# A change to a kernel

A Trainium2 kernel in Tile. Each change is traced through the code before it is run; then its result is given, and at the end why.

## The inputs

From the reference program:

~~~python
kernel_name = 'mk_conv_seq_d2_conv_nchw512_ba0c9a'
def setup_inputs(seed: int = 0):
    np.random.seed(seed)
    _w = jnp.asarray
    def _rec_inputs():
        import jax
        import jax.numpy as jnp
        _gk = jax.random.key(seed)
        x = -0.0003929 + 0.9999 * jax.random.normal(jax.random.fold_in(_gk, 1), (8, 512, 64, 64), jnp.float32)
        return x
    x = _rec_inputs()
    def _L0_conv_setup():
        import jax, jax.numpy as jnp
        import numpy as np
        B, C, H, W = (8, 512, 64, 64)
        K = 8
        def conv1x1(x, w, b):
            return jnp.einsum('bchw,oc->bohw', x, w) + b[None, :, None, None]
        def maxpool2x2(x):
            b, c, h, w = x.shape
            return x.reshape(b, c, h // 2, 2, w // 2, 2).max(axis=(3, 5))
        key = jax.random.key(seed)
        ks = jax.random.split(key, 9)
        Cqk, Cv = (C // K, C // 2)
        sc = lambda fan_in: 1.0 / np.sqrt(fan_in)
        return {'x': jax.random.normal(ks[0], (B, C, H, W), jnp.float32), 'Wf': jax.random.normal(ks[1], (Cqk, C), jnp.float32) * sc(C), 'bf': jnp.zeros((Cqk,), jnp.float32), 'Wg': jax.random.normal(ks[2], (Cqk, C), jnp.float32) * sc(C), 'bg': jnp.zeros((Cqk,), jnp.float32), 'Wh': jax.random.normal(ks[3], (Cv, C), jnp.float32) * sc(C), 'bh': jnp.zeros((Cv,), jnp.float32), 'Wv': jax.random.normal(ks[4], (C, Cv), jnp.float32) * sc(Cv), 'bv': jnp.zeros((C,), jnp.float32), 'gamma': jnp.float32(0.5)}
    _L0_conv_all = _L0_conv_setup()
    _L0_conv_in = {k: v for k, v in _L0_conv_all.items() if k in ('Wf', 'bf', 'Wg', 'bg', 'Wh', 'bh', 'Wv', 'bv', 'gamma', )}
    del _L0_conv_all
    def _L1_conv_setup():
        import jax, jax.numpy as jnp
        import numpy as np
        PARAM = 10.0
        EPS = 1e-10
        def delu(x):
            return PARAM * jax.nn.relu(x) + jnp.exp(PARAM * jnp.minimum(x, 0.0))
        key = jax.random.key(seed)
        ks = jax.random.split(key, 8)
        B, C, H, W = (8, 512, 64, 64)
        d = C // 8
        x = jax.random.normal(ks[0], (B, C, H, W), dtype=jnp.float32)
        wq = jax.random.normal(ks[1], (d, C), dtype=jnp.float32) * 0.02
        bq = jnp.zeros((d,), dtype=jnp.float32)
        wk = jax.random.normal(ks[2], (d, C), dtype=jnp.float32) * 0.02
        bk = jnp.zeros((d,), dtype=jnp.float32)
        wv = jax.random.normal(ks[3], (C, C), dtype=jnp.float32) * 0.02
        bv = jnp.zeros((C,), dtype=jnp.float32)
        gamma = jnp.zeros((1,), dtype=jnp.float32) + 0.5
        return {'x': x, 'wq': wq, 'bq': bq, 'wk': wk, 'bk': bk, 'wv': wv, 'bv': bv, 'gamma': gamma}
    _L1_conv_all = _L1_conv_setup()
    _L1_conv_in = {k: v for k, v in _L1_conv_all.items() if k in ('wq', 'bq', 'wk', 'bk', 'wv', 'bv', 'gamma', )}
    del _L1_conv_all
    return {
        "x": x,
        "L0_conv_Wf": _L0_conv_in["Wf"],
        "L0_conv_bf": _L0_conv_in["bf"],
        "L0_conv_Wg": _L0_conv_in["Wg"],
        "L0_conv_bg": _L0_conv_in["bg"],
        "L0_conv_Wh": _L0_conv_in["Wh"],
        "L0_conv_bh": _L0_conv_in["bh"],
        "L0_conv_Wv": _L0_conv_in["Wv"],
        "L0_conv_bv": _L0_conv_in["bv"],
        "L0_conv_gamma": _L0_conv_in["gamma"],
        "L1_conv_wq": _L1_conv_in["wq"],
        "L1_conv_bq": _L1_conv_in["bq"],
        "L1_conv_wk": _L1_conv_in["wk"],
        "L1_conv_bk": _L1_conv_in["bk"],
        "L1_conv_wv": _L1_conv_in["wv"],
        "L1_conv_bv": _L1_conv_in["bv"],
        "L1_conv_gamma": _L1_conv_in["gamma"],
    }
~~~

## The kernel

This version passes the check below. Parts that the changes do not touch are left out, as marked.

~~~python
from contextlib import ExitStack
import concourse.bass as bass
import concourse.tile as tile
from concourse import mybir
from concourse._compat import with_exitstack
from concourse.masks import make_identity
F32 = mybir.dt.float32
U16 = mybir.dt.uint16
AF = mybir.ActivationFunctionType
ALU = mybir.AluOpType
AX = mybir.AxisListType
PARAM = 10.0
EPS = 1e-10
P = 128
QP = 32
CH = 512
SAFE = 1e27
@with_exitstack
def tile_two_attention_blocks(
    ctx: ExitStack,
    tc: tile.TileContext,
    x: bass.AP,
# ... lines 23 to 39 left out
):
    nc = tc.nc
    B, C, H, W = x.shape
    N = H * W
    D = WfT.shape[1]
    CV = WhT.shape[1]
    KT = C // P
    VT = CV // P
    NCHUNK = N // CH
    M = N // 4
    MT = M // P
    NT = CH // P
    TOTAL = B * NCHUNK
    HN = CH // 2
# ... lines 54 to 56 left out
    const = ctx.enter_context(tc.tile_pool(name="const", bufs=1))
    w_fg = const.tile([P, KT, 2 * D], F32, name="w_fg")
    nc.scalar.dma_start(out=w_fg[:, :, 0:D], in_=WfT.rearrange("(k p) o -> p k o", p=P))
    nc.scalar.dma_start(out=w_fg[:, :, D : 2 * D], in_=WgT.rearrange("(k p) o -> p k o", p=P))
    w_h = const.tile([P, KT, CV], F32, name="w_h")
    nc.scalar.dma_start(out=w_h, in_=WhT.rearrange("(k p) o -> p k o", p=P))
    b_fg = const.tile([P, 1], F32, name="b_fg")
    nc.scalar.dma_start(out=b_fg[0:D], in_=bf.rearrange("(p o) -> p o", o=1))
    nc.scalar.dma_start(out=b_fg[D : 2 * D], in_=bg.rearrange("(p o) -> p o", o=1))
    b_h = const.tile([P, VT], F32, name="b_h")
    nc.scalar.dma_start(out=b_h, in_=bh.rearrange("(k p) -> p k", p=P))
    w_v = const.tile([P, VT, C], F32, name="w_v")
    b_v0 = const.tile([P, KT], F32, name="b_v0")
    g0 = const.tile([P, 1], F32, name="g0")
    w_kqk = const.tile([P, KT, 3 * D], F32, name="w_kqk")
    b_kq = const.tile([P, 2], F32, name="b_kq")
    b_v1 = const.tile([P, C], F32, name="b_v1")
    g1 = const.tile([P, 1], F32, name="g1")
    ident = const.tile([P, P], F32, name="ident")
    make_identity(nc, ident)
    two = const.tile([P, D], F32, name="two")
    nc.gpsimd.tensor_tensor(two, ident[:, 0:D], ident[:, D : 2 * D], ALU.add)
    ones = const.tile([P, P], F32, name="ones")
    nc.gpsimd.memset(ones, 1.0)
    kk = const.tile([P, CH], F32, name="kk")
    kb = const.tile([P, P], F32, name="kb")
    nc.gpsimd.memset(kb, 0.0)
    gb_v0 = const.tile([P, KT], F32, name="gb_v0")
    b10_kq = const.tile([P, 2], F32, name="b10_kq")
    def winograd_weights(name, a11, a12, a21, a22, shape):
        t = const.tile([P, 4] + shape, F32, name=name)
        s1, s2, s3, s4 = (t[:, i] for i in range(4))
        def form():
            nc.vector.tensor_tensor(s1, a21, a22, ALU.add)
            nc.vector.tensor_tensor(s2, s1, a11, ALU.subtract)
            nc.vector.tensor_tensor(s3, a11, a21, ALU.subtract)
            nc.vector.tensor_tensor(s4, a12, s2, ALU.subtract)
        return {1: a11, 2: a12, 3: s4, 4: a22, 5: s1, 6: s2, 7: s3}, form
# ... lines 95 to 117 left out
    def prepare_late():
        nc.vector.tensor_scalar(gb_v0, b_v0, g0, None, ALU.mult)
        nc.vector.tensor_scalar(w_v, w_v, g0, None, ALU.mult)
        form_w_v7()
        nc.vector.tensor_scalar(b10_kq, b_kq, PARAM, None, ALU.mult)
        nc.vector.tensor_scalar(b_v1, b_v1, g1, None, ALU.mult)
    chk = const.tile([P, 2, TOTAL], F32, name="chk")
    def half(e):
        return slice(e * D, (e + 1) * D)
    def run(ctx, general):
        xa = ctx.enter_context(tc.tile_pool(name="xa", bufs=1))
        xb = ctx.enter_context(tc.tile_pool(name="xb", bufs=1))
        yc = ctx.enter_context(tc.tile_pool(name="yc", bufs=2))
        image = ctx.enter_context(tc.tile_pool(name="image", bufs=2))
        fpool = ctx.enter_context(tc.tile_pool(name="fpool", bufs=9))
        qpool = ctx.enter_context(tc.tile_pool(name="qpool", bufs=5))
        work1 = ctx.enter_context(tc.tile_pool(name="work1", bufs=1))
        work = ctx.enter_context(tc.tile_pool(name="work", bufs=2))
        temp = ctx.enter_context(tc.tile_pool(name="temp", bufs=7))
        turned = ctx.enter_context(tc.tile_pool(name="turned", bufs=1))
        small = ctx.enter_context(tc.tile_pool(name="small", bufs=4))
        rows = ctx.enter_context(tc.tile_pool(name="rows", bufs=2, space=bass.MemoryType.DRAM))
        psum = ctx.enter_context(tc.tile_pool(name="psum", bufs=8, space=bass.MemoryType.PSUM))
        def bank(name):
            return psum.tile([P, CH], F32, tag="m", name=name)
        def scratch(name):
            return temp.tile([P, CH], F32, tag="t", name=name)
        def blocks(name, tag):
            return work1.tile([P, 4, HN], F32, tag=tag, name=name)
        LEAD = NCHUNK + 1
        x_a, x_b = {}, {}
        def load_a(a):
            b, j = divmod(a, NCHUNK)
            if a == LEAD - 2:
                x_a[a] = xb.tile([P, KT, CH], F32, tag="xb", name=f"xa_{a}")
            elif a < LEAD - 2 and a % 3 < 2:
                if a == 0:
                    x_a["early"] = work1.tile([P, 2, KT, CH], F32, tag="E", name="x_early")
                x_a[a] = x_a["early"][:, a % 3]
            else:
                x_a[a] = xa.tile([P, KT, CH], F32, tag="xa", name=f"xa_{a}")
            if a == 0:
                for k in range(KT):
                    nc.sync.dma_start(out=x_a[a][:, k, :], in_=xr[b, :, k, bass.ts(j, CH)])
            else:
                if a == 1:
                    nc.gpsimd.tensor_copy(x_a[a][0:1, 0, 0:1], w_fg[0:1, 0, 2 * D - 1 : 2 * D])
                nc.sync.dma_start(out=x_a[a], in_=xr[b, :, :, bass.ts(j, CH)])
        def waits(s):
            return TOTAL - NCHUNK <= s < TOTAL - 1
        def load_b(s):
            b, j = divmod(s, NCHUNK)
            if waits(s - 1) and s % 2:
                x_b[s] = xa.tile([P, KT, CH], F32, tag="xa", name=f"xb_{s}")
            else:
                x_b[s] = xb.tile([P, KT, CH], F32, tag="xb", name=f"xb_{s}")
            nc.sync.dma_start(out=x_b[s], in_=xr[b, :, :, bass.ts(j, CH)])
        st = {}
        fgs, fs, vps = {}, {}, {}
        th, hs, es, sums, totals, rq, rtots, te, os_, to = ({} for _ in range(10))
        pxs, x_last, stored, late = [], {}, {}, {}
        kTs, xTs, pks, qq, halves, turned_halves = ({} for _ in range(6))
        def pool(dst, src):
            nc.vector.tensor_reduce(
                dst.rearrange("p (a b) -> p a b", b=W // 2),
                src.rearrange("p (a r b c) -> p a b r c", r=2, b=W // 2, c=2),
                AX.XY, ALU.max,
            )
        def image_of(a):
            b, j = divmod(a, NCHUNK)
            if j == 0 and b not in st:
                st[b] = {
                    "g": image.tile([P, MT // 2, P], F32, tag="g", name=f"g_{b}"),
                    "vT": image.tile([P, MT, CV], F32, tag="vT", name=f"vT_{b}"),
                    "ks": image.tile([P, NCHUNK], F32, tag="ks", name=f"ks_{b}"),
                    "G": image.tile([P, C], F32, tag="G", name=f"G_{b}"),
                }
            return st[b]
        def a_fg(a, at, t, t_f):
            j = a % NCHUNK
            def product():
                fg = fgs[a] = bank(f"fg_{a}")
                for k in range(KT):
                    nc.tensor.matmul(
                        fg, w_fg[:, k, :], x_a[a][:, k, :], start=(k == 0), stop=(k == KT - 1)
                    )
            def out_g():
                gp = work1.tile([P, P], F32, tag="gp", name=f"gp_{a}")
                pool(gp[D : 2 * D, :], fgs[a][D : 2 * D, :])
                nc.vector.tensor_scalar(
                    image_of(a)["g"][half(j % 2), j // 2, :], gp[D : 2 * D, :], b_fg[D : 2 * D],
                    None, ALU.add,
                )
            def out_f():
                fg = fgs[a]
                f = fs[a] = fpool.tile([P, CH], F32, tag="f", name=f"f_{a}")
                for e in range(2):
                    nc.scalar.activation(f[half(e)], fg[0:D], AF.Identity, bias=b_fg[0:D])
            at(t, product)
            at(t_f, out_f)
            at(t + 3.5, out_g)
        def a_h(a, at, t_sums, t, t_out_3, t_pool):
            hk = KT // 2
            def sums_of_x():
                b11, b12, b21, b22 = (
                    x_a[a][:, bass.ts(i, hk), bass.ts(j, HN)] for i in range(2) for j in range(2)
                )
                ta, tb = blocks(f"tha_{a}", "T2"), blocks(f"thb_{a}", "T3")
                t1, t2, t3, t4 = (u[:, bass.ts(i, hk), :] for u in (ta, tb) for i in range(2))
                nc.gpsimd.tensor_tensor(t1, b12, b11, ALU.subtract)
                nc.gpsimd.tensor_tensor(t2, b22, t1, ALU.subtract)
                nc.gpsimd.tensor_tensor(t3, b22, b12, ALU.subtract)
                nc.gpsimd.tensor_tensor(t4, t2, b21, ALU.subtract)
                th[a] = {1: b11, 2: b21, 3: b22, 4: t4, 5: t1, 6: t2, 7: t3}
            m = {}
            def product(i):
                m[i] = bank(f"H{i}_{a}")[:, 0:HN]
                for k in range(hk):
                    nc.tensor.matmul(
                        m[i], w_h7[i][:, k, :], th[a][i][:, k, :], start=(k == 0), stop=(k == hk - 1)
                    )
            def copy_1():
                u = m["m1"] = scratch(f"h1_{a}")
                nc.scalar.copy(u[:, 0:HN], m[1])
            def out_1():
                h = hs[a] = blocks(f"h_{a}", "T4").rearrange("p (v j) n -> p v (j n)", v=VT)
                nc.vector.tensor_tensor(h[:, 0, 0:HN], m["m1"][:, 0:HN], m[2], ALU.add)
            def out_2():
                h, u, w = hs[a], m["m1"], scratch(f"h2_{a}")
                u2, u3 = u[:, HN:CH], w[:, 0:HN]
                nc.vector.tensor_tensor(u2, u[:, 0:HN], m[6], ALU.add)
                nc.vector.tensor_tensor(h[:, 0, HN:CH], u2, m[5], ALU.add)
                nc.vector.tensor_tensor(h[:, 0, HN:CH], h[:, 0, HN:CH], m[3], ALU.add)
                m["u2"], m["u3"] = u2, u3
            def out_3():
                h, u2, u3 = hs[a], m["u2"], m["u3"]
                nc.vector.tensor_tensor(u3, u2, m[7], ALU.add)
                nc.vector.tensor_tensor(h[:, 1, HN:CH], u3, m[5], ALU.add)
                nc.vector.tensor_tensor(h[:, 1, 0:HN], u3, m[4], ALU.subtract)
            def out_pool():
                vp = vps[a] = work1.tile([P, VT, P], F32, tag="vp", name=f"vp_{a}")
                for v in range(VT):
                    pool(vp[:, v, :], hs[a][:, v, :])
            at(t_sums, sums_of_x)
            for i, n in ((1, 0), (2, 2), (3, 3), (6, 5), (5, 6), (7, 7), (4, 8)):
                at(t + 0.86 * n, product, i)
            at(t + 2.0, copy_1)
            at(t + 4.45, out_1)
            at(t + 6.1, out_2)
            at(t_out_3, out_3)
            at(t_pool, out_pool)
        def bias_v(a):
            for v in range(VT):
                vp = vps[a][:, v, :]
                nc.scalar.activation(vp, vp, AF.Identity, bias=b_h[:, v : v + 1])
        def split_v(a):
            w = work1.tile([P, 2, CH], U16, tag="w0", name=f"wv_{a}").rearrange("p h n -> p (h n)")
            w = halves["v", a] = w[:, 0 : 2 * CV]
            w = w.rearrange("p (h v n) -> p h v n", h=2, v=VT)
            nc.scalar.copy(w, vps[a].bitcast(U16).rearrange("p v (n h) -> p h v n", h=2))
        def turn_v(a):
            u = work1.tile([P, 2 * NT, P], U16, tag="u0", name=f"uv_{a}")[:, 0 : 2 * VT, :]
            turned_halves["v", a] = u
            nc.sync.dma_start_transpose(out=u, in_=halves["v", a])
        def join_v(a):
            b, j = divmod(a, NCHUNK)
            v = st[b]["vT"][:, j, :].bitcast(U16).rearrange("p (v c h) -> p h v c", v=VT, h=2)
            nc.scalar.copy(v, turned_halves["v", a].rearrange("p (h v) c -> p h v c", h=2))
        def a_turn(a):
            b, j = divmod(a, NCHUNK)
            vT = bank(f"pvT_{a}")
            for v in range(VT):
                nc.tensor.transpose(vT[:, bass.ts(v, P)], vps[a][:, v, :], ident)
            nc.scalar.copy(st[b]["vT"][:, j, :], vT[:, 0:CV])
        def sums_of_v(b):
# ... lines 293 to 296 left out
            s1, s2, s3, s4 = (
                work1.tile([P, hm, P], F32, tag=f"S{i}", name=f"S{i}_{b}") for i in range(1, 5)
# ... lines 299 to 304 left out
        def weigh(s, i):
            g = st[s // NCHUNK]["g"]
            sc = [bank(f"s_{s}_{i}_{e}") for e in range(2)]
            for e in range(2):
                nc.tensor.matmul(sc[e], g[half(e), i, :], fs[s][half(e), :], start=True, stop=True)
            if i == 0:
                es[s] = work1.tile([P, MT, CH], F32, tag="E", name=f"E_{s}")
            for e in range(2):
                nc.scalar.activation(es[s][:, 2 * i + e, :], sc[e], AF.Exp)
        def weigh_general(s, t):
            g = st[s // NCHUNK]["g"]
            sc = [bank(f"s_{s}_{t}_{e}") for e in range(2)]
            for e in range(2):
                nc.tensor.matmul(
                    sc[e], fs[s][half(e), bass.ts(t, P)], g[half(e), :, :], start=True, stop=True
                )
            nmaxs = []
            for e in range(2):
                nmaxs.append(small.tile([P, 1], F32, tag="nmax", name=f"nmax_{s}_{t}_{e}"))
                nc.vector.tensor_reduce(nmaxs[e], sc[e], AX.X, ALU.max, negate=True)
            nc.vector.tensor_tensor(nmaxs[0], nmaxs[0], nmaxs[1], ALU.min)
            if t == 0:
                es[s] = work1.tile([P, MT, CH], F32, tag="E", name=f"E_{s}")
            for e in range(2):
                p = scratch(f"p_{s}_{t}_{e}")
                nc.scalar.activation(p, sc[e], AF.Exp, bias=nmaxs[0])
                tr = bank(f"tr_{s}_{t}_{e}").rearrange("p (i n) -> p i n", n=P)
                for i in range(MT // 2):
                    nc.tensor.transpose(tr[:, i, :], p[:, bass.ts(i, P)], ident)
                for i in range(MT // 2):
                    nc.vector.tensor_copy(es[s][:, 2 * i + e, bass.ts(t, P)], tr[:, i, :])
        def weigh_two(s, i):
            (weigh_general if general else weigh)(s, i)
            (weigh_general if general else weigh)(s, i + 1)
        def sum_of_e(s, m):
            if m == 2:
                r = sums[s] = work1.tile([P, 2, CH], F32, tag="r", name=f"r_{s}")
                nc.vector.tensor_tensor(r, es[s][:, 0:2, :], es[s][:, 2:4, :], ALU.add)
            elif m < MT:
                nc.vector.tensor_tensor(sums[s], sums[s], es[s][:, m : m + 2, :], ALU.add)
            else:
                r = sums[s]
                nc.vector.tensor_tensor(r[:, 0, :], r[:, 0, :], r[:, 1, :], ALU.add)
        def by_quarters(s):
            return 1 < s < TOTAL - NCHUNK
        def total(s):
            if not by_quarters(s):
                totals[s] = bank(f"tot_{s}")
                nc.tensor.matmul(totals[s], ones, sums[s][:, 0, :], start=True, stop=True)
                return
            pt = totals[s] = bank(f"tot_{s}")[:, 0:P]
            for i in range(NT):
                nc.tensor.matmul(
                    pt[bass.ts(i, QP), :], ones[:, 0:QP], sums[s][:, 0, bass.ts(i, P)],
                    start=True, stop=True,
                )
        def invert(s):
            if by_quarters(s):
                rq[s] = work1.tile([P, P], F32, tag="rq", name=f"rq_{s}")
            else:
                rq[s] = rtots[s] = bank(f"rtot_{s}") if s else scratch(f"rtot_{s}")
            nc.vector.reciprocal(rq[s], totals[s])
        def spread_inverses(s):
            d = rows.tile([NT, P], F32, tag="rd", name=f"rd_{s}")
            nc.sync.dma_start(out=d, in_=rq[s][0:P:QP, :])
            u = rtots[s] = scratch(f"rb_{s}")
            nc.sync.dma_start(out=u, in_=d.rearrange("(o i) n -> o (i n)", o=1).to_broadcast([P, CH]))
        def keep_inverses(s):
            u, rtots[s] = rtots[s], bank(f"rtot_{s}")
            nc.scalar.copy(rtots[s], u)
        def look(s):
            pt = totals[s]
            nc.scalar.activation(pt, pt, AF.Copy, accum_out=chk[:, 0, s : s + 1])
            nc.scalar.activation(pt, rq[s], AF.Copy, accum_out=chk[:, 1, s : s + 1])
        def block(s, i, j):
            return es[s][:, bass.ts(i, MT // 2), bass.ts(j, HN)]
        def normalize_block(s, i, j):
            b = block(s, i, j)
            r = rtots[s][:, bass.ts(j, HN)].unsqueeze(1).to_broadcast([P, MT // 2, HN])
            nc.vector.tensor_tensor(b, b, r, ALU.mult)
        def sums_of_e(s, i):
            if i == 1:
                te[s] = {1: block(s, 0, 0), 2: block(s, 1, 0), 3: block(s, 1, 1)}
                te[s][5] = blocks(f"T1_{s}", "T1")
                nc.vector.tensor_tensor(te[s][5], block(s, 0, 1), block(s, 0, 0), ALU.subtract)
            elif i == 2:
                te[s][6] = blocks(f"T2_{s}", "T2")
                nc.vector.tensor_tensor(te[s][6], block(s, 1, 1), te[s][5], ALU.subtract)
            elif i == 3:
                te[s][7] = blocks(f"T3_{s}", "T3")
                nc.vector.tensor_tensor(te[s][7], block(s, 1, 1), block(s, 0, 1), ALU.subtract)
            else:
                te[s][4] = blocks(f"T4_{s}", "T4")
                nc.vector.tensor_tensor(te[s][4], te[s][6], block(s, 1, 0), ALU.subtract)
        def attend(s, at, ts):
            v7, hm, m = st[s // NCHUNK]["v7"], MT // 2, {}
            def product(i):
                m[i] = bank(f"M{i}_{s}")[:, 0:HN]
                for k in range(hm):
                    nc.tensor.matmul(
                        m[i], v7[i][:, k, :], te[s][i][:, k, :], start=(k == 0), stop=(k == hm - 1)
                    )
                if i == 1:
                    m["m1"] = scratch(f"m1_{s}")
                    nc.scalar.copy(m["m1"][:, 0:HN], m[1])
            def out_2():
                o = os_[s] = work1.tile([P, VT, CH], F32, tag="o", name=f"o_{s}")
                nc.vector.tensor_tensor(o[:, 0, 0:HN], m["m1"][:, 0:HN], m[2], ALU.add)
            def out_6():
                m["u3"] = scratch(f"u3_{s}")
                m["u2"] = m["m1"][:, HN:CH]
                nc.vector.tensor_tensor(m["u2"], m["m1"][:, 0:HN], m[6], ALU.add)
            def out_5():
                o = os_[s]
                nc.vector.tensor_tensor(o[:, 0, HN:CH], m["u2"], m[5], ALU.add)
                nc.vector.tensor_tensor(o[:, 0, HN:CH], o[:, 0, HN:CH], m[3], ALU.add)
                to[s] = blocks(f"to_{s}", "T1")
                nc.vector.tensor_tensor(to[s][:, 0], o[:, 0, HN:CH], o[:, 0, 0:HN], ALU.subtract)
            def out_7():
                o, u3 = os_[s], m["u3"][:, 0:HN]
                nc.vector.tensor_tensor(u3, m["u2"], m[7], ALU.add)
                nc.vector.tensor_tensor(o[:, 1, HN:CH], u3, m[5], ALU.add)
            def out_4():
                o, u3 = os_[s], m["u3"][:, 0:HN]
                nc.vector.tensor_tensor(o[:, 1, 0:HN], u3, m[4], ALU.subtract)
                nc.vector.tensor_tensor(to[s][:, 1], o[:, 1, HN:CH], to[s][:, 0], ALU.subtract)
                nc.vector.tensor_tensor(to[s][:, 2], o[:, 1, HN:CH], o[:, 0, HN:CH], ALU.subtract)
                nc.vector.tensor_tensor(to[s][:, 3], to[s][:, 1], o[:, 1, 0:HN], ALU.subtract)
            outs = {2: out_2, 6: out_6, 5: out_5, 7: out_7, 4: out_4}
            for i, (t, t_out) in ts.items():
                at(t, product, i)
                if i in outs:
                    at(t_out, outs[i])
        def project(s, at, t, t_store):
            m = {}
            def of_x(i, j):
                return x_b[s][:, 2 * i : 2 * i + 2, bass.ts(j, HN)]
            def product(i):
                o, u = os_[s], to[s]
                b = {
                    1: o[:, 0, 0:HN], 2: o[:, 1, 0:HN], 3: o[:, 1, HN:CH],
                    4: u[:, 3], 5: u[:, 0], 6: u[:, 1], 7: u[:, 2],
                }[i]
                more = i in (6, 5, 3)
                if not more:
                    m[i] = bank(f"N{i}_{s}").rearrange("p (k n) -> p k n", k=2)
                a = m[1] if more else m[i]
                for k in range(2):
                    nc.tensor.matmul(
                        a[:, k, :], w_v7[i][:, bass.ts(k, P)], b, start=not more and k == 0,
                        stop=True, skip_group_check=more or k > 0,
                    )
            def evict(ij):
                u = scratch(f"n{ij[0]}{ij[1]}_{s}").rearrange("p (k n) -> p k n", k=2)
                for k in range(2):
                    c = 2 * ij[0] + k
                    nc.scalar.activation(
                        u[:, k, :], m[1][:, k, :], AF.Identity, bias=gb_v0[:, c : c + 1]
                    )
                nc.gpsimd.tensor_tensor(of_x(*ij), of_x(*ij), u, ALU.add)
            def add(ij, i, op):
                nc.vector.tensor_tensor(of_x(*ij), of_x(*ij), m[i], op)
            def add_rest():
                for k in range(2):
                    x = x_b[s][:, k, HN:CH]
                    nc.vector.scalar_tensor_tensor(
                        x, m[1][:, k, :], gb_v0[:, k : k + 1], x, ALU.add, ALU.add
                    )
            def store():
                b, j = divmod(s, NCHUNK)
                nc.sync.dma_start(out=outr[b, :, :, bass.ts(j, CH)], in_=x_b[s])
# ... lines 476 to 487 left out
        def features(s):
            e = s % 2
            pk = bank(f"pk_{s}")
            for i in range(KT):
                nc.tensor.matmul(
                    pk, w_kqk[:, i, e * D : (e + 2) * D], x_b[s][:, i, :],
                    start=(i == 0), stop=(i == KT - 1),
                )
            pks[s] = pk
        def features_exp(s):
            e, pk = s % 2, pks[s]
            ex, r = pks[s] = scratch(f"e_{s}"), scratch(f"r_{s}")
            nc.scalar.activation(ex, pk, AF.Exp, bias=b10_kq[:, e : e + 1], scale=PARAM)
            nc.scalar.activation(r, pk, AF.Relu, bias=b10_kq[:, e : e + 1], scale=PARAM)
        def features_sum(s):
            b, j = divmod(s, NCHUNK)
            ex, r = pks[s]
            if j % 2 == 0:
                qq[s // 2] = qpool.tile([P, CH], F32, tag="qq", name=f"qq_{s // 2}")
            nc.vector.scalar_tensor_tensor(
                kk, ex, 1.0, r, ALU.min, ALU.add, accum_out=st[b]["ks"][:, j : j + 1]
            )
        def copy_q(s):
            q = half(1 - s % 2)
            nc.scalar.copy(qq[s // 2][q, :], kk[q, :])
        def split_k(s):
            k = half(s % 2)
            w = halves["k", s] = work1.tile([P, 2, CH], U16, tag="w2", name=f"wk_{s}")
            nc.scalar.copy(w[k], kk[k].bitcast(U16).rearrange("p (n h) -> p h n", h=2))
        def turn_k_halves(s):
            u = work1.tile([P, 2 * NT, P], U16, tag="u2", name=f"uk_{s}")
            u = u.rearrange("p i c -> p (i c)")[:, 0 : 2 * NT * D]
            u = turned_halves["k", s] = u.rearrange("p (i c) -> p i c", c=D)
            w = halves["k", s][half(s % 2)]
            nc.sync.dma_start_transpose(out=u, in_=w.rearrange("p h n -> p (h n)"))
        def join_k(s):
            kT = kTs[s] = work.tile([P, NT, D], F32, tag="kT", name=f"kT_{s}")
            nc.gpsimd.tensor_copy(
                kT.bitcast(U16).rearrange("p t (c h) -> p h t c", h=2),
                turned_halves["k", s].rearrange("p (h t) c -> p h t c", h=2),
            )
        def split_x(s, k):
            w = halves[s, k] = work1.tile([P, 2, CH], U16, tag=f"w{k}", name=f"w_{s}_{k}")
            nc.scalar.copy(w, x_b[s][:, k, :].bitcast(U16).rearrange("p (n h) -> p h n", h=2))
        def turn_halves(s, k):
            u = turned_halves[s, k] = work1.tile(
                [P, 2 * NT, P], U16, tag=f"u{k}", name=f"u_{s}_{k}"
            )
            nc.sync.dma_start_transpose(out=u, in_=halves[s, k].rearrange("p h n -> p (h n)"))
        def join_x(s, k):
            if s not in xTs:
                xTs[s] = turned.tile([P, NT, C], F32, tag="xT", name=f"xT_{s}")
            v = xTs[s].bitcast(U16).rearrange("p t (k c h) -> p k h t c", k=KT, h=2)
            u = turned_halves[s, k].rearrange("p (h t) c -> p h t c", h=2)
            nc.scalar.copy(v[:, k], u)
        def turn_x(s):
            pxs[:] = [bank(f"px_{s}_{t}") for t in range(NT)]
            for t in range(NT):
                for k in range(KT):
                    nc.tensor.transpose(pxs[t][:, bass.ts(k, P)], x_b[s][:, k, bass.ts(t, P)], ident)
        def copy_x(s):
            xTs[s] = turned.tile([P, NT, C], F32, tag="xT", name=f"xT_{s}")
            for t in range(NT):
                if t < NT // 2:
                    nc.vector.tensor_copy(xTs[s][:, t, :], pxs[t])
                else:
                    nc.scalar.copy(xTs[s][:, t, :], pxs[t])
        def turn_k(s):
            pt = bank(f"pkT_{s}").rearrange("p (t n) -> p t n", n=P)
            for t in range(NT):
                nc.tensor.transpose(pt[:, t, :], kk[:, bass.ts(t, P)], ident)
            kTs[s] = work.tile([P, NT, D], F32, tag="kT", name=f"kT_{s}")
            nc.scalar.copy(kTs[s], pt[:, :, half(s % 2)])
# ... lines 561 to 563 left out
            def product():
                pg = m["pg"] = bank(f"pg_{s}")
                for t in range(NT):
                    nc.tensor.matmul(
                        pg[half(t % 2), :], kTs[s][:, t, :], xTs[s][:, t, :],
                        start=(t < 2), stop=(t >= NT - 2),
                    )
            def out():
                if j == 0:
                    nc.vector.tensor_copy(G, m["pg"])
                else:
                    nc.vector.tensor_tensor(G, G, m["pg"], ALU.add)
            at(t, product)
            at(t_out, out)
        def load_wv1(b):
            if b < B - 1:
                w = yc.tile([P, KT, C], F32, tag="y", name=f"w_v1_{b}")
            else:
                w = image.tile([P, KT, C], F32, tag="vT", name=f"w_v1_{b}")
            st[b]["w_v1"] = w
            nc.sync.dma_start(out=w, in_=wv1r)
        def start_kb(b):
            s = st[b]
            kp = small.tile([P, 1], F32, tag="kp", name=f"kp_{b}")
# ... lines 588 to 590 left out
            kx = small.tile([P, 1], F32, tag="kx", name=f"kx_{b}")
            nc.vector.tensor_copy(kx[0:D], kp[D : 2 * D])
            nc.vector.tensor_copy(kx[D : 2 * D], kp[0:D])
            ksum = s["ksum"] = image.tile([P, 1], F32, tag="ksum", name=f"ksum_{b}")
# ... lines 595 to 599 left out
        def turn_G(b, at, t):
            s = st[b]
            def product():
                pt = bank(f"pGT_{b}").rearrange("p (k d) -> p k d", d=P)[:, :, 0:D]
                for k in range(KT):
                    nc.tensor.matmul(
                        pt[:, k, :], s["G"][:, bass.ts(k, P)], two, start=True, stop=True
                    )
                gT = s["gT"] = work1.tile([P, KT, D], F32, tag="gT", name=f"gT_{b}")
                nc.scalar.mul(gT, pt, g1)
            at(t, product)
        def make_KV(b, at, t, t_out):
            s = st[b]
            hc = C // 2
            def product():
                pkv = s["pkv"] = bank(f"pkv_{b}")
                for k in range(KT):
                    for h in range(2):
                        nc.tensor.matmul(
                            pkv[half(h), 0:hc], s["gT"][:, k, :], s["w_v1"][:, k, bass.ts(h, hc)],
                            start=(k == 0), stop=(k == KT - 1),
                        )
            def out():
                kv = s["kv"] = work1.tile([P, C], F32, tag="kv", name=f"kv_{b}")
                for h in range(2):
                    c = bass.ts(h, hc)
                    nc.vector.scalar_tensor_tensor(
                        kv[half(h), c], b_v1[half(h), c], s["ksum"][half(h)], s["pkv"][half(h), 0:hc],
                        ALU.mult, ALU.add,
                    )
                nc.gpsimd.tensor_copy(kv[half(1), 0:hc], kv[half(0), 0:hc])
                nc.vector.tensor_copy(kv[half(0), hc:C], kv[half(1), hc:C])
            at(t, product)
            at(t_out, out)
        def normalize(pair, at, t, t_invert, t_out):
            m = {}
            def product():
                pd = m["pd"] = bank(f"pd_{pair}")[:, 0:P]
                for i in range(NT):
                    nc.tensor.matmul(
                        pd[bass.ts(i, QP), :], kb[:, D - QP // 2 : D + QP // 2],
                        qq[pair][:, bass.ts(i, P)], start=True, stop=True,
                    )
            def inversion():
                rd = work1.tile([P, P], F32, tag="rq", name=f"rq_pd_{pair}")
                nc.vector.reciprocal(rd, m["pd"])
                d = rows.tile([2 * NT, P], F32, tag="rn", name=f"rn_{pair}_row")
                nc.sync.dma_start(out=d, in_=rd[0 : P : QP // 2, :])
                rn = m["rn"] = scratch(f"rn_{pair}")
                for e in range(2):
                    row = d.rearrange("(i e) n -> e i n", e=2)[e : e + 1]
                    nc.sync.dma_start(
                        out=rn[half(e)].rearrange("p (i n) -> p i n", n=P),
                        in_=row.to_broadcast([D, NT, P]),
                    )
            def out():
                nc.vector.tensor_tensor(qq[pair], qq[pair], m["rn"], ALU.mult)
# ... lines 657 to 659 left out
        def finish(pair, ks, at, t, t_out):
            b, jp = divmod(pair, NCHUNK // 2)
            m = {}
            def product():
                kv = st[b]["kv"]
                y = m["y"] = yc.tile([P, 2, 2, CH], F32, tag="y", name=f"y_{pair}_{ks[0]}")
                for i, k in enumerate(ks):
                    for e in range(2):
                        pa = bank(f"pa_{pair}_{k}_{e}")
                        hf = half(1 - e)
                        nc.tensor.matmul(
                            pa, kv[hf, bass.ts(k, P)], qq[pair][hf, :], start=True, stop=True
                        )
                        nc.scalar.copy(y[:, i, e, :], pa)
            def out():
                nc.gpsimd.dma_start(
                    out=outr[b, :, ks[0] : ks[0] + 2, bass.ts(jp, 2 * CH)],
                    in_=m["y"].rearrange("p k e n -> p k (e n)"), accum_op=ALU.add,
                )
            at(t, product)
            if t_out is None:
                late["out"] = out
            else:
                at(t_out, out)
        def place(s, *tiles):
            b, j = divmod(s, NCHUNK)
            x_last[s] = []
            for t in tiles:
                k, n = len(x_last[s]), t.shape[1]
                nc.sync.dma_start(out=t, in_=outr[b, :, k : k + n, bass.ts(j, CH)])
                stored.setdefault(s, []).append((t, k, n))
                x_last[s] += [t[:, i, :] for i in range(n)]
        def place_first(s):
            place(s, *(fpool.tile([P, 1, CH], F32, tag="f", name=f"x1_{s}_{k}") for k in range(KT)))
        def place_small(s, tag):
            place(s, *(
                work1.tile([P, 1, CH], F32, tag=f"{tag}{k}", name=f"x1_{s}_{k}") for k in range(KT)
            ))
        def place_half(s, *tags):
            place(s, *(work1.tile([P, 2, CH], F32, tag=t, name=f"x1_{s}_{t}") for t in tags))
        def place_two(s):
            e = work1.tile([P, MT, CH], F32, tag="E", name=f"x1_{s}")
            place(s, e[:, 0:KT, :])
            place(s + 1, e[:, KT:MT, :])
        def divisors(pair):
            if "d" not in late:
                late["d"] = bank("d").rearrange("p (i t e) -> p i t e", t=NT, e=2)[:, 0 : NCHUNK // 2]
            for t in range(NT):
                nc.tensor.matmul(
                    late["d"][:, pair % (NCHUNK // 2), t, :], qq[pair][:, bass.ts(t, P)],
                    kb[:, 0:P:D], start=True, stop=True,
                )
        def invert_divisors(n):
            if n == 0:
                late["rd"] = small.tile([P, NCHUNK // 2, NT, 2], F32, tag="rd", name="rd")
            i = slice(2 * n, 2 * n + 2)
            nc.vector.reciprocal(late["rd"][:, i], late["d"][:, i])
        def spread(pair):
            u = scratch(f"u_{pair}")
            r = late["rd"][:, pair % (NCHUNK // 2)].rearrange("p t e -> p (t e)")
            nc.scalar.copy(
                u.rearrange("p (i d) -> p i d", d=D), r.unsqueeze(2).to_broadcast([P, 2 * NT, D])
            )
            sp = late[pair] = bank(f"sp_{pair}")
            for t in range(NT):
                nc.tensor.transpose(sp[:, bass.ts(t, P)], u[:, bass.ts(t, P)], ident)
        def scale(pair):
            nc.vector.tensor_tensor(qq[pair], qq[pair], late[pair], ALU.mult)
# ... lines 728 to 742 left out
        def store_last(pair, h):
            for s in (2 * pair, 2 * pair + 1):
                b, j = divmod(s, NCHUNK)
                for t, k, n in stored[s]:
                    if n == KT:
                        t, k, n = t[:, bass.ts(h, KT // 2), :], h * KT // 2, KT // 2
                    if k // (KT // 2) == h:
                        nc.sync.dma_start(out=outr[b, :, k : k + n, bass.ts(j, CH)], in_=t)
        def step(s):
            here, after = 0 <= s < TOTAL, 0 <= s + 1 < TOTAL
            a = s + LEAD
            b, j = divmod(s, NCHUNK)
            b_c = b - 1
# ... lines 756 to 758 left out
            def at(t, fn, *args):
                work.append((t, len(work), fn, args))
            if here and s <= TOTAL - NCHUNK:
                at(0.5, load_b, s)
            if TOTAL - NCHUNK <= s < TOTAL - 1:
                at(24.9, load_b, s + 1)
            if 0 <= a and a + 2 < LEAD:
                at(0.0, load_a, a + 2)
            if LEAD <= a + 1 < TOTAL:
                at(38.5, load_a, a + 1)
            if c_here and here and j == 0:
                at(0.6, load_wv1, b_c)
            if here:
                attend(s, at, {
                    1: (0.0, None), 2: (1.7, 3.5), 3: (3.9, None), 6: (14.4, 16.1), 5: (16.2, 20.5),
                    7: (17.9, 21.8), 4: (19.6, 22.5),
                })
                at(-0.6, sums_of_e, s, 3)
                at(0.3, sums_of_e, s, 4)
            if 0 <= s - 1 < TOTAL:
                late_k = waits(s - 1)
                if late_k:
# ... lines 781 to 783 left out
                    at(26.25, copy_q, s - 1)
                elif here:
                    at(0.1, copy_q, s - 1)
                else:
                    at(-0.5, features_exp, s - 1)
                    at(-0.4, features_sum, s - 1)
                    at(-0.39, copy_q, s - 1)
                if late_k:
                    for i, k in enumerate((2, 3, 0, 1)):
                        at(13.2 + 0.1 * i, join_x, s - 1, k)
                elif here:
                    at(-0.45, join_x, s - 1, 3)
                    at(1.8, join_x, s - 1, 0)
                    at(2.3, join_x, s - 1, 1)
                if here:
                    if late_k:
                        at(29.3, turn_k, s - 1)
                    else:
                        at(3.6, join_k, s - 1)
                if here:
                    gather(s - 1, at, *((30.9, 32.6) if late_k else (12.6, 13.5)))
            if c_here and here and j == 0:
                at(0.2, start_kb, b_c)
                turn_G(b_c, at, 21.2 if a < TOTAL else 19.5)
                if a >= TOTAL:
                    make_KV(b_c, at, 21.4, 24.2)
            if s == TOTAL - NCHUNK:
                at(8.0, late["out"])
            if c_here and here and j == 1 and a <= TOTAL:
                make_KV(b_c, at, 5.5, 5.55)
            if c_here and here and j == 0:
                normalize(pair, at, 12.65, 13.7, 38.6)
            if c_here and here and j % 2 == 1 and j < NCHUNK - 1:
                normalize(pair + 1, at, 12.65, 13.7, 38.6)
            if c_here and here and j % 2 == 1:
                cover = a == TOTAL
                finish(pair, (0, 1), at, 21.4 if cover else 9.2, 24.9 if cover else 22.6)
                finish(pair, (2, 3), at, 32.4 if cover else 10.9, None if cover else 22.7)
            if 0 <= a < TOTAL:
                a_h(a, at, 19.7, 29.1, 38.2 if here else 36.9, 38.4 if here else 37.8)
                a_fg(a, at, 21.3, 28.35 if here and j == 0 else 26.0)
            if 0 <= a - 1 < TOTAL:
                at(18.5, bias_v, a - 1)
                early = a == NCHUNK
                if early:
                    at(24.9, a_turn, a - 1)
                else:
                    at(18.6, split_v, a - 1)
                    at(18.7, turn_v, a - 1)
                    at(32.0, join_v, a - 1)
                if a % NCHUNK == 0:
                    at(25.0 if early else 39.0, sums_of_v, (a - 1) // NCHUNK)
            if s == -2:
                at(31.2, weigh_two, 0, 0)
                at(31.3, weigh_two, 0, 2)
                for m, t in ((2, 33.6), (4, 33.7), (6, 35.3), (8, 35.4)):
                    at(t, sum_of_e, 0, m)
            if after:
                n = s + 1
                if here:
                    at(5.7, weigh_two, n, 0)
                    at(7.5, weigh_two, n, 2)
                    for m, t in ((2, 9.3), (4, 10.6), (6, 11.8), (8, 13.1)):
                        at(t, sum_of_e, n, m)
                if not here:
                    t, t_invert = 24.85, 24.86
                elif s == 0 or a == TOTAL:
                    t, t_invert = 21.2, 22.6
                elif a > TOTAL and s % 2 == 0:
                    t, t_invert = 19.55, 19.6
                else:
                    t, t_invert = 16.1 if j % 2 == 1 and c_here else 17.85, 18.0
                at(t, total, n)
                at(t_invert, invert, n)
                if by_quarters(n):
                    at(18.01, spread_inverses, n)
                    at(23.0, keep_inverses, n)
                if not general:
                    at(28.4 if t_invert > 22 else 21.5, look, n)
                at(24.3 if here else 24.87, normalize_block, n, 0, 1)
                at(26.0, normalize_block, n, 0, 0)
                at(27.3, normalize_block, n, 1, 1)
                at(29.2, normalize_block, n, 1, 0)
                at(33.6, sums_of_e, n, 1)
                at(36.0, sums_of_e, n, 2)
            if here:
                project(s, at, 24.8, 37.6)
                if not waits(s):
                    at(35.0, features, s)
                    if s < TOTAL - 1:
                        at(37.2, features_exp, s)
                        at(37.3, features_sum, s)
                        at(37.4, split_k, s)
                        at(37.5, turn_k_halves, s)
                if s < TOTAL - 1:
                    for i, k in enumerate((2, 3, 0, 1)):
                        at(33.8 + i, split_x, s, k)
                        at(33.9 + i, turn_halves, s, k)
                    if not waits(s):
                        at(37.35, join_x, s, 2)
                else:
                    at(40.4, turn_x, s)
            if not general and s == -LEAD:
                at(0.1, load_late)
            if not general and s == -5:
                at(0.0, prepare_late)
            first = TOTAL - NCHUNK
            if s == TOTAL - 4:
                at(30.0, load_wv1, B - 1)
            if s == TOTAL - 2:
                at(37.3, place_first, first)
            if s == TOTAL - 1:
                at(0.7, place_small, first + 1, "w")
                at(5.0, place_small, first + 2, "u")
                at(22.0, place_half, first + 3, "T2", "T3")
                at(22.1, place_two, first + 5)
                at(36.9, place_half, first + 4, "T1", "T4")
            if s == TOTAL:
                pairs = [first // 2 + i for i in range(NCHUNK // 2)]
                x_last[s - 1] = [x_b[s - 1][:, k, :] for k in range(KT)]
# ... lines 904 to 927 left out
                        at(8.5 + 4 * i + 2 * h, store_last, p, h)
            for _, _, fn, args in sorted(work, key=lambda w: w[:2]):
                fn(*args)
        load_a(0)
        load_a(1)
        for s in range(-LEAD, TOTAL + 1):
            step(s)
    ENGINES = {
# ... lines 936 to 938 left out
    with ExitStack() as stack, tc.manual_schedule(engines=ENGINES):
        run(stack, general=False)
    least = const.tile([P, 1], F32, name="least")
    good = const.tile([P, 2 * TOTAL], F32, name="good")
    nc.vector.tensor_scalar(good, chk.rearrange("p c s -> p (c s)"), SAFE, None, ALU.is_lt)
    nc.vector.tensor_reduce(least, good, AX.X, ALU.min)
    with tc.tile_pool(name="row", bufs=1, space=bass.MemoryType.PSUM) as last:
        row = last.tile([1, P], F32, name="row")
        nc.tensor.transpose(row, least, ident)
        nc.vector.tensor_reduce(least[0:1], row, AX.X, ALU.min)
    bad = const.tile([1, 1], mybir.dt.int32, name="bad")
    nc.vector.tensor_scalar(bad, least[0:1], 0.5, None, ALU.is_lt)
    again = nc.values_load(bad, min_val=0, max_val=1, skip_runtime_bounds_check_because="0 or 1")
    with tc.If(again > 0):
        with ExitStack() as stack, tc.manual_schedule(engines=ENGINES):
            run(stack, general=True)
_TURNED = ["L0_conv_Wf", "L0_conv_Wg", "L0_conv_Wh", "L0_conv_Wv", "L1_conv_wq", "L1_conv_wk", "L1_conv_wv"]
_INS = [
# ... lines 957 to 960 left out
_OUT = ((8, 512, 64, 64), "float32")
def kernel(**inputs):
# ... lines 963 to 967 left out
    for name in _INS:
# ... lines 969 to 975 left out
        args.append(
            nc.dram_tensor(f"in_{name}_dram", a.shape, mybir.dt.from_np(a.dtype), kind="ExternalInput").ap()
        )
    dt = mybir.dt.from_np(_np.dtype(_OUT[1]))
    args.append(nc.dram_tensor("out_0_dram", _OUT[0], dt, kind="ExternalOutput").ap())
# ... lines 981 to 985 left out
~~~

## The check

Each version is built for the chip and then run in the instruction-level simulator with its race detector on. The run must end, and the outputs must be finite and agree with the reference within bounds. A version can fail by a data race, a semaphore race, a deadlock, NaN or inf, wrong values, a read of memory that it has not written, or a refusal by the build. The simulator fills memory that was never written with NaN and refuses most reads of bytes that still belong to an earlier tile. Tile gives a tile its slot at its first write; tiles of one tag take their slots in the order in which the code first writes them, while other ready work may be reordered; a deadlock over slots is found when the kernel is built.

## Change 1, to the kernel above

~~~diff
--- before.py
+++ after.py
@@ -193,7 +193,7 @@
                     "G": image.tile([P, C], F32, tag="G", name=f"G_{b}"),
                 }
             return st[b]
-        def a_fg(a, at, t, t_f):
+        def a_fg(a, at, t, t_f, t_g):
             j = a % NCHUNK
             def product():
                 fg = fgs[a] = bank(f"fg_{a}")
@@ -215,7 +215,7 @@
                     nc.scalar.activation(f[half(e)], fg[0:D], AF.Identity, bias=b_fg[0:D])
             at(t, product)
             at(t_f, out_f)
-            at(t + 3.5, out_g)
+            at(t_g, out_g)
         def a_h(a, at, t_sums, t, t_out_3, t_pool):
             hk = KT // 2
             def sums_of_x():
@@ -265,7 +265,10 @@
             at(t + 4.45, out_1)
             at(t + 6.1, out_2)
             at(t_out_3, out_3)
-            at(t_pool, out_pool)
+            if t_pool is None:
+                late["pool", a] = out_pool
+            else:
+                at(t_pool, out_pool)
         def bias_v(a):
             for v in range(VT):
                 vp = vps[a][:, v, :]
@@ -346,7 +349,7 @@
                 r = sums[s]
                 nc.vector.tensor_tensor(r[:, 0, :], r[:, 0, :], r[:, 1, :], ALU.add)
         def by_quarters(s):
-            return 1 < s < TOTAL - NCHUNK
+            return s < TOTAL - NCHUNK
         def total(s):
             if not by_quarters(s):
                 totals[s] = bank(f"tot_{s}")
@@ -362,13 +365,20 @@
             if by_quarters(s):
                 rq[s] = work1.tile([P, P], F32, tag="rq", name=f"rq_{s}")
             else:
-                rq[s] = rtots[s] = bank(f"rtot_{s}") if s else scratch(f"rtot_{s}")
+                rq[s] = rtots[s] = bank(f"rtot_{s}")
             nc.vector.reciprocal(rq[s], totals[s])
         def spread_inverses(s):
             d = rows.tile([NT, P], F32, tag="rd", name=f"rd_{s}")
             nc.sync.dma_start(out=d, in_=rq[s][0:P:QP, :])
             u = rtots[s] = scratch(f"rb_{s}")
             nc.sync.dma_start(out=u, in_=d.rearrange("(o i) n -> o (i n)", o=1).to_broadcast([P, CH]))
+        def spread_now(s):
+            rtots[s] = bank(f"rtot_{s}")
+            for i in range(NT):
+                row = ident[:, i * QP : i * QP + 1].to_broadcast([P, P])
+                nc.tensor.matmul(
+                    rtots[s][:, bass.ts(i, P)], row, rq[s], start=True, stop=True
+                )
         def keep_inverses(s):
             u, rtots[s] = rtots[s], bank(f"rtot_{s}")
             nc.scalar.copy(rtots[s], u)
@@ -769,10 +779,14 @@
             if c_here and here and j == 0:
                 at(0.6, load_wv1, b_c)
             if here:
-                attend(s, at, {
+                ts = {
                     1: (0.0, None), 2: (1.7, 3.5), 3: (3.9, None), 6: (14.4, 16.1), 5: (16.2, 20.5),
                     7: (17.9, 21.8), 4: (19.6, 22.5),
-                })
+                }
+                if s == 0:
+                    ts.update({5: (4.0, 4.6), 6: (4.1, 4.5), 7: (4.2, 4.7), 4: (4.3, 4.8)})
+                    at(0.2, late["pool", LEAD - 1])
+                attend(s, at, ts)
                 at(-0.6, sums_of_e, s, 3)
                 at(0.3, sums_of_e, s, 4)
             if 0 <= s - 1 < TOTAL:
@@ -820,19 +834,23 @@
                 finish(pair, (0, 1), at, 21.4 if cover else 9.2, 24.9 if cover else 22.6)
                 finish(pair, (2, 3), at, 32.4 if cover else 10.9, None if cover else 22.7)
             if 0 <= a < TOTAL:
-                a_h(a, at, 19.7, 29.1, 38.2 if here else 36.9, 38.4 if here else 37.8)
-                a_fg(a, at, 21.3, 28.35 if here and j == 0 else 26.0)
+                a_h(
+                    a, at, 19.7, 29.1, 38.2 if here else 36.9,
+                    None if s in (-2, -1) else 38.4 if here else 37.8,
+                )
+                a_fg(a, at, 21.3, 28.35 if here and j == 0 else 26.0, 29.0 if s == -1 else 24.8)
             if 0 <= a - 1 < TOTAL:
-                at(18.5, bias_v, a - 1)
                 early = a == NCHUNK
+                at(25.0 if early else 18.5, bias_v, a - 1)
                 if early:
-                    at(24.9, a_turn, a - 1)
+                    at(24.87, late["pool", a - 1])
+                    at(29.2, a_turn, a - 1)
                 else:
                     at(18.6, split_v, a - 1)
                     at(18.7, turn_v, a - 1)
                     at(32.0, join_v, a - 1)
                 if a % NCHUNK == 0:
-                    at(25.0 if early else 39.0, sums_of_v, (a - 1) // NCHUNK)
+                    at(29.25 if early else 39.0, sums_of_v, (a - 1) // NCHUNK)
             if s == -2:
                 at(31.2, weigh_two, 0, 0)
                 at(31.3, weigh_two, 0, 2)
@@ -847,7 +865,9 @@
                         at(t, sum_of_e, n, m)
                 if not here:
                     t, t_invert = 24.85, 24.86
-                elif s == 0 or a == TOTAL:
+                elif s == 0:
+                    t, t_invert = 25.7, 25.75
+                elif a == TOTAL:
                     t, t_invert = 21.2, 22.6
                 elif a > TOTAL and s % 2 == 0:
                     t, t_invert = 19.55, 19.6
@@ -855,15 +875,16 @@
                     t, t_invert = 16.1 if j % 2 == 1 and c_here else 17.85, 18.0
                 at(t, total, n)
                 at(t_invert, invert, n)
-                if by_quarters(n):
+                if n < 2:
+                    at(27.4 if n else 29.15, spread_now, n)
+                elif by_quarters(n):
                     at(18.01, spread_inverses, n)
                     at(23.0, keep_inverses, n)
                 if not general:
                     at(28.4 if t_invert > 22 else 21.5, look, n)
-                at(24.3 if here else 24.87, normalize_block, n, 0, 1)
-                at(26.0, normalize_block, n, 0, 0)
-                at(27.3, normalize_block, n, 1, 1)
-                at(29.2, normalize_block, n, 1, 0)
+                ts = {0: (29.2, 29.3, 33.5, 33.52), 1: (27.45, 27.5, 28.7, 29.2)}
+                for i, t in zip((1, 0, 3, 2), ts.get(n, (24.3, 26.0, 27.3, 29.2))):
+                    at(t, normalize_block, n, i // 2, i % 2)
                 at(33.6, sums_of_e, n, 1)
                 at(36.0, sums_of_e, n, 2)
             if here:
@@ -928,6 +949,10 @@
                         at(8.5 + 4 * i + 2 * h, store_last, p, h)
             for _, _, fn, args in sorted(work, key=lambda w: w[:2]):
                 fn(*args)
+        if not general:
+            busy = bank("busy")[:, 0:P]
+            for _ in range(36):
+                nc.tensor.matmul(busy, ones, ones, start=True, stop=True)
         load_a(0)
         load_a(1)
         for s in range(-LEAD, TOTAL + 1):
~~~

### Trace

Step 1. The hunks in order.
- `a_fg` takes `t_g`, so `out_g` gets its own time (bank `fg_a`, tags `gp`, `g`).
- `a_h` may store `out_pool` under `late["pool", a]` (tags `vp`, `T4`).
- `by_quarters` becomes `s < TOTAL - NCHUNK`, so chunks 0 and 1 join (`tot`, `rq`).
- `invert` loses the scratch form.
- `spread_now` is new: four matmuls into bank `rtot_s`, reading `ident` and `rq`.
- `attend` for s = 0 gets earlier products and outs, and `late["pool", 8]` at 0.2.
- `a_h`, `a_fg`, `bias_v`, `a_turn` and `sums_of_v` get new times.
- Times of `total`, `invert` and `normalize_block` change for n = 0 and 1.
- `busy` is one bank with 36 matmuls.

Constants: TOTAL = 64, NCHUNK = 8, LEAD = 9, KT = 4, MT = 8, NT = 4, HN = 256. Work inside a step is emitted sorted by time.

Step 2. `t_g`. `at(t, product)` is at 21.3, and `t_g` is 24.8 except at s = -1, where it is 29.0. The old value was 21.3 + 3.5 = 24.8, so only a = 8 moves. Bank `fg_8` then lives from 21.3 to 29.0, with `out_f` at 26.0. Both reads follow the write, and `gp_7` was finished one step earlier.

Step 3. Deferred pool: is each closure stored before it is fetched? At s = -2, a = 7, `late["pool", a] = out_pool` runs. At s = -1, a = 8, `early` fetches key 7, and `a_h(8)` stores key 8. At s = 0 the fetch uses `LEAD - 1` = 8. Both keys exist in either run, as `late` is made inside `run`.

Is `vps` set before use? Step -1 has pool 24.87, `bias_v` 25.0, `a_turn` 29.2, `sums_of_v` 29.25. Step 0 has pool 0.2, `bias_v(8)` 18.5, `split_v` 18.6. At s = -2, chunk 6 was pooled in step -3 at 37.8. Every reader follows its writer.

Step 4. Slots of `T4` and `vp`, one buffer each. `h_7` is first written in step -2 at 33.55 and last read at 24.87 of step -1. `h_8` is first written at 33.55 of step -1 and last read at 0.2 of step 0. `T4_0` is written by `at(0.3, sums_of_e, s, 4)`. The gap 0.2 to 0.3 is narrow but in the right order, so the release needs nothing that comes after the new tile. For `vp`, `vp_7` ends at 29.2 of step -1 and `vp_8` begins at 0.2 of step 0.

Step 5. `total` and `invert` for 0 and 1. Four matmuls write `pt[bass.ts(i, QP), :]`, partitions 0-31, 32-63, 64-95, 96-127, 128 columns each. All 128 rows of `totals` are written, so `reciprocal` into the [128, 128] `rq` reads no unwritten bytes. `look` writes [128, 128] onto `pt` from `rq`, with matching shapes. In step -1 the order is total 24.85, invert 24.86, look 28.4; in step 0 it is 25.7, 25.75, 28.4, since 25.75 > 22. `rq_2` is written in step 1, after the last read of `rq_1`.

Step 6. `spread_now`: are operands and result right? `row` is `ident[:, 32i:32i+1]` broadcast to [128, 128], so row[k, m] is 1 only where k = 32i. The matmul gives out[m, n] = rq[32i, n], put at columns 128i to 128i+127. Row 32i of `rq` holds the inverses of columns 128i onward: i = 0 gives 0-127, i = 3 gives 384-511. All four fill the 512-column bank.

Zero times finite entries adds nothing. An infinite entry could make NaN on the fast path only from a zero or subnormal total, and `look` records both totals and inverses against `SAFE`.

The stationary operand is fp32 in SBUF with a step of zero along the free dimension; dim 0 still steps one row, which is what the Trainium skill's SBUF page requires. The skill states no bar to a zero free step in the stationary operand; whether the builder has one cannot be read here, and the method itself is used on tile slices elsewhere.

Each matmul has `start=True, stop=True` on separate columns of one bank. By the PSUM page a later `first_mm` clears bits, not data, and nothing accumulates afterwards, so the earlier quarters stay.

Step 7. Readers of `rtots`. For n = 0 spread is at 29.15, and blocks (0,1), (0,0), (1,1), (1,0) follow at 29.2, 29.3, 33.5, 33.52. For n = 1 spread is at 27.4, and blocks follow at 27.45, 27.5, 28.7, 29.2. `zip((1, 0, 3, 2), ...)` gives i // 2, i % 2 in that same order, and the default times match the old ones. `sums_of_e(n, 1)` at 33.6 reads normalized blocks. VectorE takes one PSUM input here, which is allowed. Rebinding `ts` happens after `attend` has consumed the old dictionary.

Step 8. Early `attend(0)`. `te` 5 and 6 are formed in step -1 at 33.6 and 36.0, 7 at -0.6, 4 at 0.3; the products run at 4.0 to 4.3. `out_2` 3.5 makes `o`, `out_6` 4.5 makes `u2`, `out_5` 4.6 makes `to`, then `out_7` 4.7 and `out_4` 4.8. `to_0` takes `T1` after product 5 at 4.0 has read `T1_0`. E_0 is last read at 3.9, and `E_1` begins at 5.7. `v7` is formed at 29.25 of step -1, after `a_turn` supplies the last row block; parts of `sums_of_v` are left out.

Step 9. Could the eight banks deadlock? Step -1: `fg_8` and `tot_0`, both done by 29.0; then H1, `rtot_0`, `pvT_7` (copied at once), H2, H3, H6. At 33.4 `rtot_0`, H2, H3 and H6 are live, and 33.52 frees the first.

Step 0: M3, M5, M6, M7 and M4 make five at 4.3, all freed by 4.8, before `weigh_two` at 5.7. From 27.4 to 28.35 there are `fg_9`, `tot_1`, `rtot_1` and at most four N banks (items 6, 5 and 3 reuse `m[1]`), seven in all. Formerly `tot_1` and `rtot_1` opened earlier and ended no sooner, so pressure falls. The order inside `project` is partly left out, but `not more` bounds its banks at four.

Step 10. `busy`. `ones` is set by `nc.gpsimd.memset(ones, 1.0)` before `run`; the output is [128, 128] in one bank, never read, so it can disturb no value. Its accessors are all on TensorE and need nothing later, so its slot frees.

Step 11. Weighing. No fault was found in order, slots, values or shapes. The riskiest new access is the zero-step stationary `row` against `rq`; the value is closed by `rq[s]` having all rows written through `pt[bass.ts(i, QP), :]`. What remains is builder refusal of that operand, or a slot cycle through the unprinted times of `project`. The forecast is a pass.

Verdict before the run: it passes the check (chance of passing: 85 in 100).

### Result

The version passed the check. It also gave the right result on a Trainium2 chip.

## Why change 1 passed

A near version deadlocked:

~~~text
DeadlockException: Deadlock detected!
Tile tha_9_897 (needed by I-899, InstTensorTensor from kernel.py::227) is waiting for a slot of tag 'T2' of pool 'work1' (bufs=1); all of that tag's slots are held by T2_0_794.
Tile T4_0_810 (needed by I-811, InstTensorTensor from kernel.py::408) is waiting for a slot of tag 'T4' of pool 'work1' (bufs=1); all of that tag's slots are held by h_8_777.
If the tiles on a line above must be live at the same time, raise bufs= for their tag or give some of them another tag.
  line 1006, in kernel: with tile.TileContext(nc) as tc:
~~~

From that version to this one:

~~~diff
--- before.py
+++ after.py
@@ -786,5 +786,5 @@
                 if s == 0:
                     ts.update({5: (4.0, 4.6), 6: (4.1, 4.5), 7: (4.2, 4.7), 4: (4.3, 4.8)})
-                    at(3.6, late["pool", LEAD - 1])
+                    at(0.2, late["pool", LEAD - 1])
                 attend(s, at, ts)
                 at(-0.6, sums_of_e, s, 3)
~~~

The tightest place is tag `T4` of `work1`, which has one buffer. The change defers chunk 8's pool out of step -1, so `h_8` keeps that slot into step 0. There `at(0.3, sums_of_e, s, 4)` writes `T4_0` into the same tag.

`at(0.2, late["pool", LEAD - 1])` puts the last reads of `h_8` just before that write. Both are VectorE work. `out_pool` needs only `h_8`, which is complete after `out_3` at 36.9 of step -1, and the `vp` slot, whose tile `vp_7` is last read at 29.2 of step -1. So the slot is released without anything that follows `T4_0`.

The near version differs only in 3.6 for 0.2. Its pool is emitted after the `T4_0` write. That write waits for `h_8`, whose remaining reader stands behind it. The message says so: `T4_0_810`, needed by I-811, waits for tag `T4`, held by `h_8_777`. The `tha_9_897` line is likely downstream: it waits for `T2_0_794`, which I-811 reads as `te[s][6]` and product 6 reads at 4.1.

The slot rule is in the stated check and the message: a slot is taken at first write, and with one buffer the earlier holder must be released first; what decides is that `tc.manual_schedule` fixes VectorE's order here, so a last read emitted behind that write cannot run ahead of it.

The trace in hindsight. The forecast was right. Step 4 decided it: 0.2 before 0.3, with a release that needs nothing later, is exactly the margin that the near version loses. Step 11 ranked the zero-step `row` operand as the riskiest access; the near run points to the `T4` order instead.

One statement is false. Step 1: "Times of `total`, `invert` and `normalize_block` change for n = 0 and 1". For n = 0, `total` and `invert` stay at 24.85 and 24.86; only n = 1 moves them, from 21.2 and 22.6 to 25.7 and 25.75.

Steps 8 and 9 rested partly on left-out lines of `sums_of_v` and `project`. The result settles both of step 11's doubts: the builder accepts the operand and finds no slot cycle. The reported chip run gave the right result too.

To carry over. When a change defers the last read of a single-buffer tile into a later step, check that this read needs nothing behind the first write of the next tile of the same tag; where both run on one engine whose order `tc.manual_schedule` fixes, as on VectorE here, this read must also be emitted before that write.
